# A change to a kernel

A Trainium2 kernel in Tile for eight cores. Each change is traced through the code before it is run; then its result is given, and at the end why.

## The inputs

From the reference program:

~~~python
kernel_name = 'mk_vit_tower_d1_tok_img768_r4_7cfedf'
~~~

The reference program's inputs, by name, type and shape, before any split over the cores:

~~~text
x: bfloat16 [64, 12, 224, 224]
L0_tok_channel_weights: bfloat16 [12, 192]
L0_attn_w_qkv: bfloat16 [192, 576]
L0_attn_w_proj: bfloat16 [192, 192]
L0_attn_b_proj: bfloat16 [192]
L0_ffn_router_w: bfloat16 [8, 192]
L0_ffn_w1: bfloat16 [8, 192, 768]
L0_ffn_b1: bfloat16 [8, 768]
L0_ffn_w2: bfloat16 [8, 768, 192]
L0_ffn_b2: bfloat16 [8, 192]
~~~

## The kernel

This version passes the check below.

~~~python
import numpy as np
import concourse.bass as bass
import concourse.tile as tile
from concourse import mybir
from concourse.libnrt import PhysicalAddress, get_dma_mask_from_physical, logical_to_physical_core_id
F32 = mybir.dt.float32
BF = mybir.dt.bfloat16
U32 = mybir.dt.uint32
I32 = mybir.dt.int32
ALU = mybir.AluOpType
ACTF = mybir.ActivationFunctionType
AX = mybir.AxisListType
NB = 8
P = 98
NH, D, C = 12, 16, 192
E, FF = 8, 768
CAP = 13 * 128
NT = 32
ROW = 98
NTOK = 2 * P * NB
WS = 1152
def input_shard_spec():
    return {"x": (("core_a", "core_b", "hbm"), None, None, None)}
def _consts():
    bf = np.zeros((128, 128 + 98 + 128 + 128), np.float32)
    bf[:, 0:128] = np.eye(128)
    bf[:98, 128:226] = np.triu(np.ones((98, 98)), 1)
    bf[:, 226:354] = 1.0
    bf[0, 354:482] = 1.0
    f = np.zeros((128, 14 * 3 + 1 + 8 + 8 + 13 + 32 + 1 + 2), np.float32)
    p = np.arange(128)[:, None]
    m = (p % 14 == np.arange(14)[None]).astype(np.float32)
    f[:, 0:14] = m
    f[:, 14:28] = m * (p < 56)
    f[:, 28:42] = m * (p >= 56)
    f[:, 42] = (np.arange(128) % 32 == 16)
    f[:, 43:51] = np.arange(8)
    f[:, 51:59] = np.arange(8) * CAP
    f[:, 59:72] = np.arange(13) * 128
    f[:, 72:104] = np.arange(32)
    f[:, 104] = np.arange(128)
    f[:, 105:107] = -0.5
    ids = np.zeros((128, NB * 4 + 1), np.int32)
    for b in range(NB):
        for u in range(2):
            for k in range(2):
                ids[:98, b * 4 + u * 2 + k] = 2 * (b * 196 + 2 * np.arange(98) + u) + k
    ids[:, NB * 4] = 2 * NTOK + np.arange(128)
    return bf, f, ids
def kernel(tc, ins, outs):
    nc = tc.nc
    out = outs[0]
    x = ins["x"]
    cw = ins["L0_tok_channel_weights"]
    wqkv, wproj, bproj = ins["L0_attn_w_qkv"], ins["L0_attn_w_proj"], ins["L0_attn_b_proj"]
    rw, w1, b1, w2, b2 = (ins["L0_ffn_" + n] for n in ("router_w", "w1", "b1", "w2", "b2"))
    Xd = nc.dram_tensor("xdisp", [E * CAP, ROW], U32, kind="Internal")
    Yd = nc.dram_tensor("ydisp", [2 * NTOK + 128, C], BF, kind="Internal")
    cb, cf, ci = _consts()
    cb_d, cf_d, ci_d = nc.inline_tensor(cb, "cst_b"), nc.inline_tensor(cf, "cst_f"), nc.inline_tensor(ci, "cst_i")
    const = tc.sbuf_pool(name="const", bufs=1)
    with const as cp:
        cbt = cp.tile([128, cb.shape[1]], BF, name="cbt")
        nc.gpsimd.dma_start(cbt[:], cb_d[:, :])
        cft = cp.tile([128, cf.shape[1]], F32, name="cft")
        nc.scalar.dma_start(out=cft[:], in_=cf_d[:, :])
        cit = cp.tile([128, ci.shape[1]], I32, name="cit")
        nc.scalar.dma_start(out=cit[:], in_=ci_d[:, :])
        ident, ltri, ones, sel0 = cbt[:, 0:128], cbt[:, 128:226], cbt[:, 226:354], cbt[:, 354:482]
        masks = {"A": cft[:, 0:14], "Be": cft[:, 14:28], "Bo": cft[:, 28:42]}
        onerow, iota8, ecap, iota13, iota32, iotap = (
            cft[:, 42:43], cft[:, 43:51], cft[:, 51:59], cft[:, 59:72], cft[:, 72:104], cft[:, 104:105])
        mhalf = cft[:, 105:107]
        zt = cp.tile([128, 13 * ROW], U32, name="zt")
        nc.gpsimd.memset(zt[:], 0)
        for e in range(E):
            nc.gpsimd.dma_start(out=Xd[e * CAP:(e + 1) * CAP, :].rearrange("(p t) c -> p (t c)", p=128), in_=zt[:])
        cwx = cp.tile([112, 3, C], BF, name="cwx")
        def cw_rows(c0, n):
            return cw[c0:c0 + n, :].unsqueeze(1).to_broadcast([n, 14, C])
        nc.scalar.dma_start(out=cwx[0:112, 0, :], in_=cw_rows(0, 8))
        nc.scalar.dma_start(out=cwx[0:56, 1, :], in_=cw_rows(8, 4))
        nc.scalar.dma_start(out=cwx[56:112, 1, :], in_=cw_rows(0, 4))
        nc.scalar.dma_start(out=cwx[0:112, 2, :], in_=cw_rows(4, 8))
        wq_s = cp.tile([96, 2, 576], BF, name="wq_s")
        nc.scalar.dma_start(out=wq_s[:], in_=wqkv[:, :].rearrange("(e p) n -> p e n", e=2))
        wqk = cp.tile([96, 2, 2, 3, 4, 32], BF, name="wqk")
        nc.gpsimd.memset(wqk[:], 0.0)
        for e in range(2):
            for q in range(2):
                nc.vector.tensor_scalar(
                    out=wqk[:, e, q, :, :, 0:16],
                    in0=wq_s[:, e, q * 192:(q + 1) * 192].rearrange("p (g s d) -> p g s d", g=3, s=4),
                    scalar1=0.25 if q == 0 else 1.0, scalar2=None, op0=ALU.mult)
        wpj = cp.tile([97, 2, C], BF, name="wpj")
        nc.scalar.dma_start(out=wpj[0:96, :, :], in_=wproj[:, :].rearrange("(e p) n -> p e n", e=2))
        nc.scalar.dma_start(out=wpj[96:97, 0, :], in_=bproj[:].unsqueeze(0))
        rwt_s = cp.tile([8, C], BF, name="rwt_s")
        nc.scalar.dma_start(out=rwt_s[:], in_=rw[:, :])
        rwt = cp.tile([96, 2, 8], BF, name="rwt")
        w1A = cp.tile([97, E, WS], BF, name="w1A")
        w1B = cp.tile([96, E, WS], BF, name="w1B")
        w2s = cp.tile([128, E, WS], BF, name="w2s")
        b2s = cp.tile([128, E, WS], BF, name="b2s") if False else None
        b2t = cp.tile([128, E * C], BF, name="b2t")
        h2 = cp.tile([P, NB, 2, C], F32, name="h2")
        Vp = [cp.tile([P, 2, NH, 17], BF, name=f"Vp{i}") for i in range(2)]
        atT = [cp.tile([97, 2, 196], BF, name=f"atT{i}") for i in range(2)]
        xgT = [cp.tile([97, 2, 128], BF, name=f"xgT{i}") for i in range(3)]
        for i in range(2):
            nc.gpsimd.memset(Vp[i][:, :, :, 16:17], 1.0)
            nc.gpsimd.memset(atT[i][96:97, :, :], 1.0)
        for i in range(3):
            nc.gpsimd.memset(xgT[i][96:97, :, :], 1.0)
        nc.gpsimd.memset(b2t[:], 0.0)
        S = cp.tile([P, 8], BF, name="S")
        nc.vector.memset(S[:], 0.0)
        xr = x[:, :, :, :].rearrange("b c (i k) w -> (b c i) (k w)", k=16)
        with tc.sbuf_pool(name="xp", bufs=5) as xp, \
                tc.sbuf_pool(name="wk", bufs=2) as wk, \
                tc.sbuf_pool(name="pl", bufs=4) as plp, \
                tc.psum_pool(name="ppp", bufs=1) as ppp, \
                tc.psum_pool(name="scp", bufs=2) as scp, \
                tc.psum_pool(name="mp", bufs=3) as mp:
            ps = mp.tile([96, 2, 8], BF, tag="m", name="rwps")
            for e in range(2):
                nc.tensor.transpose(out=ps[:, e, :], in_=rwt_s[:, e * 96:(e + 1) * 96], identity=ident[:8, :8])
            nc.vector.tensor_copy(rwt[:], ps[:])
            pooled = {}
            def pool_tile(t):
                xt = xp.tile([112, 3584], BF, tag="x", name="xt")
                nc.sync.dma_start(out=xt[:], in_=xr[112 * t:112 * (t + 1), :])
                pp = ppp.tile([112, 224], F32, tag="pp", name="pp")
                for kh in range(16):
                    nc.tensor.matmul(pp[:], lhsT=ident[:112, :112], rhs=xt[:, kh * 224:(kh + 1) * 224],
                                     start=kh == 0, stop=kh == 15)
                pt = plp.tile([112, 14], F32, tag="pt", name="pt")
                nc.vector.tensor_reduce(out=pt[:], in_=pp[:].rearrange("p (j k) -> p j k", k=16),
                                        axis=AX.X, op=ALU.add)
                pooled[t] = pt
            def layernorm(src, dst_of, tag):
                st = wk.tile([P, 2, 6], F32, tag=tag + "st", name="st")
                mv = wk.tile([P, 2, 2], F32, tag=tag + "mv", name="mv")
                rs = wk.tile([P, 2], F32, tag=tag + "rs", name="rs")
                for u in range(2):
                    nc.vector.bn_stats(out=st[:, u, :], in_=src[:, u, :])
                    nc.vector.bn_aggr(out=mv[:, u, :], in_=st[:, u, :])
                nc.vector.tensor_scalar(out=rs[:], in0=mv[:, :, 1], scalar1=1e-5, scalar2=None, op0=ALU.add)
                nc.gpsimd.tensor_tensor(out=rs[:], in0=rs[:], in1=mhalf[:P, :], op=ALU.pow)
                for u in range(2):
                    nc.vector.tensor_scalar(out=dst_of(u), in0=src[:, u, :], scalar1=mv[:, u, 0:1],
                                            scalar2=rs[:, u:u + 1], op0=ALU.subtract, op1=ALU.mult)
            def transpose_tokens(src_of, dst):
                pt_ = mp.tile([96, 2, 196], BF, tag="m", name="tps")
                for u in range(2):
                    for e in range(2):
                        nc.tensor.transpose(out=pt_[:, e, u * P:(u + 1) * P], in_=src_of(u, e),
                                            identity=ident[:P, :P])
                nc.scalar.activation(out=dst, in_=pt_[:], func=ACTF.Copy)
            def image(b):
                if b % 2 == 0:
                    t0 = 3 * (b // 2)
                    pool_tile(t0)
                    pool_tile(t0 + 1)
                    parts = [(t0, "A", 0), (t0 + 1, "Be", 1)]
                else:
                    t0 = 3 * (b // 2)
                    pool_tile(t0 + 2)
                    parts = [(t0 + 1, "Bo", 1), (t0 + 2, "A", 2)]
                hps = mp.tile([P, 2, C], F32, tag="m", name="hps")
                p3s = []
                for (t, mk, wi) in parts:
                    p3 = wk.tile([112, 14, 14], BF, tag=f"p3{len(p3s)}", name="p3")
                    nc.gpsimd.tensor_tensor(
                        out=p3[:], in0=pooled[t][:].unsqueeze(1).to_broadcast([112, 14, 14]),
                        in1=masks[mk][:112, :].unsqueeze(2).to_broadcast([112, 14, 14]), op=ALU.mult)
                    p3s.append((p3, wi))
                for u in range(2):
                    for i, (p3, wi) in enumerate(p3s):
                        lt = p3[:].rearrange("p i j -> p (i j)").rearrange("p (n u) -> p u n", u=2)
                        nc.tensor.matmul(hps[:, u, :], lhsT=lt[:, u, :], rhs=cwx[:, wi, :], start=i == 0, stop=i == 1)
                hs = wk.tile([P, 2, C], F32, tag="hs", name="hs")
                nc.scalar.activation(out=hs[:], in_=hps[:], func=ACTF.Copy)
                xn = wk.tile([P, 2, C], BF, tag="xn", name="xn")
                layernorm(hps, lambda u: xn[:, u, :], "a")
                xnT = wk.tile([96, 2, 196], BF, tag="xnT", name="xnT")
                transpose_tokens(lambda u, e: xn[:, u, e * 96:(e + 1) * 96], xnT[:])
                qks = []
                for g in range(3):
                    qp = mp.tile([128, 2, 196], F32, tag="m", name="qp")
                    for q in range(2):
                        for e in range(2):
                            nc.tensor.matmul(qp[:, q, :], lhsT=wqk[:, e, q, g, :, :].rearrange("p s d -> p (s d)"),
                                             rhs=xnT[:, e, :], start=e == 0, stop=e == 1)
                    qk = wk.tile([128, 2, 196], BF, tag=f"qk{g}", name="qk")
                    nc.vector.tensor_scalar(out=qk[:], in0=qp[:], scalar1=onerow, scalar2=None, op0=ALU.add)
                    qks.append(qk)
                vps = mp.tile([P, 2, C], F32, tag="m", name="vps")
                for u in range(2):
                    for e in range(2):
                        nc.tensor.matmul(vps[:, u, :], lhsT=xnT[:, e, u * P:(u + 1) * P], rhs=wq_s[:, e, 384:576],
                                         start=e == 0, stop=e == 1)
                vp = Vp[b % 2]
                nc.scalar.activation(out=vp[:, :, :, 0:16], in_=vps[:].rearrange("p u (h d) -> p u h d", h=NH),
                                     func=ACTF.Copy)
                pts = []
                for g in range(3):
                    sc = [scp.tile([P, 2, 512], F32, tag="sc", name="sc") for _ in range(2)]
                    for kt in range(2):
                        for s in range(4):
                            nc.tensor.matmul(sc[s // 2][:, s % 2, kt * 196:(kt + 1) * 196],
                                             lhsT=qks[g][32 * s:32 * s + 32, 1, kt * P:(kt + 1) * P],
                                             rhs=qks[g][32 * s:32 * s + 32, 0, :], start=True, stop=True)
                    pt = wk.tile([P, 4, 392], BF, tag=f"P{g}", name="pt")
                    nc.scalar.activation(out=pt[:, 0:2, :], in_=sc[0][:, :, 0:392], func=ACTF.Square)
                    if g == 0:
                        nc.scalar.activation(out=pt[:, 2:4, :], in_=sc[1][:, :, 0:392], func=ACTF.Square)
                    else:
                        sb = wk.tile([P, 2, 392], BF, tag="sb", name="sb")
                        nc.vector.tensor_copy(sb[:], sc[1][:, :, 0:392])
                        nc.vector.tensor_tensor(out=pt[:, 2:4, :], in0=sb[:], in1=sb[:], op=ALU.mult)
                    pts.append(pt)
                av = mp.tile([P, 2, 204], F32, tag="m", name="av")
                for u in range(2):
                    for kt in range(2):
                        nc.tensor.matmul(av[:, u, :], lhsT=ones[:P, :P], rhs=vp[:, kt, :, :].rearrange("p h d -> p (h d)"),
                                         start=kt == 0, stop=False, skip_group_check=True)
                    for h in range(NH):
                        for kt in range(2):
                            nc.tensor.matmul(av[:, u, h * 17:(h + 1) * 17],
                                             lhsT=pts[h // 4][:, h % 4, kt * 196 + u * P:kt * 196 + (u + 1) * P],
                                             rhs=vp[:, kt, h, :], start=False, stop=(h == NH - 1 and kt == 1),
                                             skip_group_check=True)
                avv = av[:].rearrange("p u (h d) -> p (u h) d", d=17)
                rec = wk.tile([P, 24], F32, tag="rec", name="rec")
                nc.vector.reciprocal(rec[:], avv[:, :, 16])
                at = wk.tile([P, 2, C], BF, tag="at", name="at")
                nc.vector.tensor_tensor(out=at[:].rearrange("p u (h d) -> p (u h) d", h=NH), in0=avv[:, :, 0:16],
                                        in1=rec[:].unsqueeze(2).to_broadcast([P, 24, 16]), op=ALU.mult)
                aT = atT[b % 2]
                transpose_tokens(lambda u, e: at[:, u, e * 96:(e + 1) * 96], aT[0:96, :, :])
                pj = mp.tile([P, 2, C], F32, tag="m", name="pj")
                for u in range(2):
                    nc.tensor.matmul(pj[:, u, :], lhsT=aT[0:97, 0, u * P:(u + 1) * P], rhs=wpj[0:97, 0, :], start=True, stop=False)
                    nc.tensor.matmul(pj[:, u, :], lhsT=aT[0:96, 1, u * P:(u + 1) * P], rhs=wpj[0:96, 1, :], start=False, stop=True)
                nc.vector.tensor_tensor(out=h2[:, b, :, :], in0=pj[:], in1=hs[:], op=ALU.add)
                xw32 = wk.tile([P, 2, 2, ROW], U32, tag="xw", name="xw")
                xw = xw32[:].bitcast(BF)
                layernorm(h2[:, b, :, :], lambda u: xw[:, u, 0, 0:C], "b")
                nc.gpsimd.tensor_copy(xw[:, :, 1, 0:C], xw[:, :, 0, 0:C])
                x2T = wk.tile([96, 2, 196], BF, tag="x2T", name="x2T")
                transpose_tokens(lambda u, e: xw[:, u, 0, e * 96:(e + 1) * 96], x2T[:])
                lg = mp.tile([P, 2, 8], F32, tag="m", name="lg")
                for u in range(2):
                    for e in range(2):
                        nc.tensor.matmul(lg[:, u, :], lhsT=x2T[:, e, u * P:(u + 1) * P], rhs=rwt[:, e, :], start=e == 0, stop=e == 1)
                ls = wk.tile([P, 2, 8], F32, tag="ls", name="ls")
                nc.vector.tensor_copy(ls[:], lg[:])
                mx = wk.tile([P, 2, 8], F32, tag="mx", name="mx")
                ix = wk.tile([P, 2, 8], U32, tag="ix", name="ix")
                for u in range(2):
                    nc.vector.max(out=mx[:, u, :], in_=ls[:, u, :])
                    nc.vector.max_index(out=ix[:, u, :], in_max=mx[:, u, :], in_values=ls[:, u, :])
                ef = wk.tile([P, 2, 2], F32, tag="ef", name="ef")
                nc.vector.tensor_copy(ef[:], ix[:, :, 0:2])
                oh = wk.tile([P, 4, 8], F32, tag="oh", name="oh")
                nc.vector.tensor_tensor(out=oh[:], in0=iota8[:P, :].unsqueeze(1).to_broadcast([P, 4, 8]),
                                        in1=ef[:].rearrange("p u k -> p (u k)").unsqueeze(2).to_broadcast([P, 4, 8]),
                                        op=ALU.is_equal)
                oc = wk.tile([P, 2, 8], BF, tag="oc", name="oc")
                ohv = oh[:].rearrange("p (u k) e -> p u k e", k=2)
                nc.vector.tensor_tensor(out=oc[:], in0=ohv[:, :, 0, :], in1=ohv[:, :, 1, :], op=ALU.add)
                rk = mp.tile([P, 2, 8], F32, tag="m", name="rk")
                nc.tensor.matmul(rk[:, 0, :], lhsT=ltri[:P, :P], rhs=oc[:, 0, :], start=True, stop=False)
                nc.tensor.matmul(rk[:, 0, :], lhsT=ones[:P, :P], rhs=S[:], start=False, stop=True)
                nc.tensor.matmul(rk[:, 1, :], lhsT=ltri[:P, :P], rhs=oc[:, 1, :], start=True, stop=False)
                nc.tensor.matmul(rk[:, 1, :], lhsT=ones[:P, :P], rhs=oc[:, 0, :], start=False, stop=False)
                nc.tensor.matmul(rk[:, 1, :], lhsT=ones[:P, :P], rhs=S[:], start=False, stop=True)
                nc.vector.tensor_tensor(out=S[:], in0=S[:], in1=oc[:, 0, :], op=ALU.add)
                nc.vector.tensor_tensor(out=S[:], in0=S[:], in1=oc[:, 1, :], op=ALU.add)
                rr = wk.tile([P, 2, 8], F32, tag="rr", name="rr")
                nc.vector.tensor_tensor(out=rr[:], in0=rk[:], in1=ecap[:P, :].unsqueeze(1).to_broadcast([P, 2, 8]), op=ALU.add)
                pm = wk.tile([P, 2, 2, 8], F32, tag="pm", name="pm")
                nc.vector.tensor_tensor(out=pm[:], in0=ohv, in1=rr[:].unsqueeze(2).to_broadcast([P, 2, 2, 8]), op=ALU.mult)
                pos = wk.tile([P, 4], F32, tag="pos", name="pos")
                nc.vector.tensor_reduce(out=pos[:], in_=pm[:].rearrange("p u k e -> p (u k) e"), axis=AX.X, op=ALU.add)
                posi = wk.tile([P, 4], U32, tag="posi", name="posi")
                nc.vector.tensor_copy(posi[:], pos[:])
                gd = wk.tile([P, 2], F32, tag="gd", name="gd")
                nc.vector.tensor_tensor(out=gd[:], in0=mx[:, :, 0], in1=mx[:, :, 1], op=ALU.subtract)
                th = wk.tile([P, 2], F32, tag="th", name="th")
                nc.scalar.activation(out=th[:], in_=gd[:], func=ACTF.Tanh, scale=0.5)
                for k in range(2):
                    nc.vector.tensor_scalar(out=xw32[:, :, k, 97].bitcast(F32), in0=th[:],
                                            scalar1=0.5 if k == 0 else -0.5, scalar2=0.5, op0=ALU.mult, op1=ALU.add)
                nc.gpsimd.tensor_copy(xw32[:, :, :, 96].bitcast(I32),
                                      cit[:P, b * 4:b * 4 + 4].rearrange("p (u k) -> p u k", u=2))
                for u in range(2):
                    for k in range(2):
                        j = u * 2 + k
                        nc.gpsimd.indirect_dma_start(
                            out=Xd[:, :], out_offset=bass.IndirectOffsetOnAxis(ap=posi[:, j:j + 1], axis=0),
                            in_=xw32[:, u, k, :], in_offset=None)
            for b in range(NB):
                image(b)
                if b == 1:
                    nc.scalar.dma_start(out=w1A[0:96, :, 0:FF], in_=w1[:, 0:96, :].rearrange("e c f -> c e f"))
                    nc.scalar.dma_start(out=w1A[96:97, :, 0:FF], in_=b1[:, :].unsqueeze(0))
                    nc.scalar.dma_start(out=w1B[:, :, 0:FF], in_=w1[:, 96:192, :].rearrange("e c f -> c e f"))
                    for m2 in range(3):
                        nc.scalar.dma_start(
                            out=w2s[:, :, m2 * 384:(m2 + 1) * 384],
                            in_=w2[:, m2 * 256:(m2 + 1) * 256, :].rearrange("e (p r) c -> p e (r c)", r=2))
                    nc.scalar.dma_start(out=b2t[0:1, :], in_=b2[:, :].rearrange("e c -> (e c)").unsqueeze(0))
            cps = mp.tile([128, 8], F32, tag="m", name="cps")
            nc.tensor.matmul(cps[:], lhsT=ones[:P, :], rhs=S[:], start=True, stop=True)
            tb = cp.tile([128, 8 * 6 + 104 + 32 * 8 * 3 + 32 * 8], F32, name="tb")
            o = [0]
            def tt(*shape):
                n = int(np.prod(shape))
                ap = tb[:, o[0]:o[0] + n]
                o[0] += n
                return ap.rearrange("p (a b) -> p a b", b=shape[1]) if len(shape) == 2 else ap
            cnt, dcnt, ntl, tend, zer = tt(8), tt(8), tt(8), tt(8), tt(8)
            nc.vector.tensor_copy(cnt, cps[:])
            nc.vector.memset(zer, 0.0)
            gt = tt(8, 13)
            nc.vector.tensor_tensor(out=gt, in0=cnt.unsqueeze(2).to_broadcast([128, 8, 13]),
                                    in1=iota13.unsqueeze(1).to_broadcast([128, 8, 13]), op=ALU.is_gt)
            nc.vector.tensor_reduce(out=ntl, in_=gt, axis=AX.X, op=ALU.add)
            nc.vector.tensor_tensor_scan(out=tend, data0=ntl, data1=zer, initial=0.0, op0=ALU.add, op1=ALU.add)
            nc.vector.tensor_tensor(out=dcnt[:, 0:7], in0=cnt[:, 1:8], in1=cnt[:, 0:7], op=ALU.subtract)
            nc.vector.tensor_scalar(out=dcnt[:, 7:8], in0=cnt[:, 7:8], scalar1=-1.0, scalar2=None, op0=ALU.mult)
            G, Gn, Gd = tt(32, 8), tt(32, 8), tt(32, 8)
            nc.vector.tensor_tensor(out=G, in0=iota32.unsqueeze(2).to_broadcast([128, 32, 8]),
                                    in1=tend.unsqueeze(1).to_broadcast([128, 32, 8]), op=ALU.is_ge)
            nc.vector.tensor_tensor(out=Gn, in0=G, in1=ntl.unsqueeze(1).to_broadcast([128, 32, 8]), op=ALU.mult)
            nc.vector.tensor_tensor(out=Gd, in0=G, in1=dcnt.unsqueeze(1).to_broadcast([128, 32, 8]), op=ALU.mult)
            ej, ts, nd = tt(32), tt(32), tt(32)
            nc.vector.tensor_reduce(out=ej, in_=G, axis=AX.X, op=ALU.add)
            nc.vector.tensor_reduce(out=ts, in_=Gn, axis=AX.X, op=ALU.add)
            nc.vector.tensor_reduce(out=nd, in_=Gd, axis=AX.X, op=ALU.add)
            kj, nv, off = tt(32), tt(32), tt(32)
            nc.vector.tensor_tensor(out=kj, in0=iota32, in1=ts, op=ALU.subtract)
            nc.vector.scalar_tensor_tensor(out=nv, in0=kj, scalar=-128.0, in1=nd, op0=ALU.mult, op1=ALU.add)
            vm = cp.tile([128, 32], U32, name="vm")
            nvc = tt(32)
            nc.vector.tensor_scalar(out=nvc, in0=nv, scalar1=cnt[:, 0:1], scalar2=None, op0=ALU.add)
            nc.vector.tensor_tensor(out=vm[:], in0=nvc, in1=iotap.to_broadcast([128, 32]), op=ALU.is_gt)
            nc.vector.tensor_scalar(out=ej, in0=ej, scalar1=7.0, scalar2=None, op0=ALU.min)
            nc.vector.tensor_scalar(out=kj, in0=kj, scalar1=12.0, scalar2=128.0, op0=ALU.min, op1=ALU.mult)
            nc.vector.scalar_tensor_tensor(out=off, in0=ej, scalar=float(CAP), in1=kj, op0=ALU.mult, op1=ALU.add)
            offi = cp.tile([128, 32], I32, name="offi")
            nc.vector.tensor_copy(offi[:], off)
            ew = cp.tile([128, 64], I32, name="ew")
            ewv = ew[:].rearrange("p (j t) -> p j t", t=2)
            nc.vector.tensor_scalar(out=ewv[:, :, 0], in0=ej, scalar1=float(WS), scalar2=None, op0=ALU.mult)
            nc.vector.tensor_scalar(out=ewv[:, :, 1], in0=ej, scalar1=float(C), scalar2=None, op0=ALU.mult)
        with tc.sbuf_pool(name="ek", bufs=3) as ek, \
                tc.psum_pool(name="upp", bufs=2) as upp, \
                tc.psum_pool(name="tpp", bufs=2) as tpp, \
                tc.psum_pool(name="ypp", bufs=2) as ypp:
            w1Af = w1A[:].rearrange("p e f -> p (e f)")
            w1Bf = w1B[:].rearrange("p e f -> p (e f)")
            w2f = w2s[:].rearrange("p e f -> p (e f)")
            for j in range(NT):
                ro = nc.sync.value_load(offi[0:1, j:j + 1], min_val=0, max_val=(E - 1) * CAP + 12 * 128)
                xg32 = ek.tile([128, ROW], U32, tag="xg", name="xg")
                xg = xg32[:].bitcast(BF)
                nc.sync.dma_start(out=xg32[:], in_=Xd[bass.ds(ro, 128), :])
                ix = ek.tile([128, 1], U32, tag="yi", name="yi")
                nc.gpsimd.tensor_copy(ix[:].bitcast(I32), cit[:, NB * 4:NB * 4 + 1])
                nc.vector.copy_predicated(out=ix[:], mask=vm[:, j:j + 1], data=xg32[:, 96:97])
                tp = tpp.tile([96, 2, 128], BF, tag="t", name="tp")
                for e in range(2):
                    nc.tensor.transpose(out=tp[:, e, :], in_=xg[:, e * 96:(e + 1) * 96], identity=ident[:, :])
                xt = xgT[j % 3]
                nc.vector.tensor_copy(xt[0:96, :, :], tp[:])
                we = nc.tensor.value_load(ew[0:1, 2 * j:2 * j + 1], min_val=0, max_val=(E - 1) * WS)
                be = nc.tensor.value_load(ew[0:1, 2 * j + 1:2 * j + 2], min_val=0, max_val=(E - 1) * C)
                up = upp.tile([128, 6, 128], F32, tag="up", name="up")
                wa = w1Af[:, bass.ds(we, FF)].rearrange("p (a n r) -> p a r n", a=3, r=2)
                wb = w1Bf[:, bass.ds(we, FF)].rearrange("p (a n r) -> p a r n", a=3, r=2)
                for m in range(6):
                    nc.tensor.matmul(up[:, m, :], lhsT=wa[:, m // 2, m % 2, :], rhs=xt[0:97, 0, :], start=True, stop=False)
                    nc.tensor.matmul(up[:, m, :], lhsT=wb[:, m // 2, m % 2, :], rhs=xt[0:96, 1, :], start=False, stop=True)
                hT = ek.tile([128, 6, 128], BF, tag="hT", name="hT")
                nc.scalar.activation(out=hT[:], in_=up[:], func=ACTF.Gelu)
                yp = ypp.tile([128, C], F32, tag="y", name="yp")
                wd = w2f[:, bass.ds(we, WS)].rearrange("p (m c) -> p m c", c=C)
                nc.tensor.matmul(yp[:], lhsT=sel0, rhs=b2t[:, bass.ds(be, C)], start=True, stop=False)
                for m in range(6):
                    nc.tensor.matmul(yp[:], lhsT=hT[:, m, :], rhs=wd[:, m, :], start=False, stop=m == 5)
                ys = ek.tile([128, C], BF, tag="ys", name="ys")
                nc.vector.tensor_scalar(out=ys[:], in0=yp[:], scalar1=xg32[:, 97:98].bitcast(F32), scalar2=None, op0=ALU.mult)
                nc.gpsimd.indirect_dma_start(
                    out=Yd[:, :], out_offset=bass.IndirectOffsetOnAxis(ap=ix[:, 0:1], axis=0),
                    in_=ys[:], in_offset=None)
        with tc.sbuf_pool(name="fin", bufs=1) as fp:
            fin = fp.tile([P, NB, 2, C], BF, name="fin")
            every = fp.tile([P, 7, NB, 2 * C], BF, name="every")
            Yv = Yd[0:2 * NTOK, :].rearrange("(b p u k) c -> p b u k c", b=NB, u=2, k=2)
            for b in range(NB):
                yt = fp.tile([P, 2, 2, C], BF, name=f"yt{b}")
                nc.sync.dma_start(out=yt[:], in_=Yv[:, b])
                eng = nc.vector if b % 2 == 0 else nc.gpsimd
                tmp = fp.tile([P, 2, C], F32, name=f"tmp{b}")
                eng.tensor_tensor(out=tmp[:], in0=yt[:, :, 0, :], in1=yt[:, :, 1, :], op=ALU.add)
                eng.tensor_tensor(out=fin[:, b], in0=tmp[:], in1=h2[:, b], op=ALU.add)
            og = out[:, :, :].rearrange("(r b) (p u) e -> r p b (u e)", r=8, u=2)
            fv = fin[:].rearrange("p b u c -> p b (u c)")
            with tc.collective(replica_groups=[list(range(8))], shared_outs=[every[:]], sems=1) as cc:
                (recv,) = cc.sems
                for arm in tc.SwitchCoreId([mybir.EngineType.Pool, mybir.EngineType.SP]):
                    r = arm.logical % 8
                    base = arm.logical - r
                    p0 = PhysicalAddress.from_phys(logical_to_physical_core_id(base, arm.node_id_4), node_id=arm.node_id_4)
                    if r == 0:
                        cc.wait_entry_barrier(synchronizes=[every[:]])
                        tot = 0
                        for s in range(1, 8):
                            mk = get_dma_mask_from_physical(logical_to_physical_core_id(base + s, arm.node_id_4), p0.phys)
                            tot += bin(mk).count("1")
                        cc.wait_inc(recv, tot, acquire=[every[:]])
                        nc.sync.dma_start(out=og[0], in_=fv)
                        for s in range(1, 8):
                            nc.sync.dma_start(out=og[s], in_=every[:, s - 1])
                    else:
                        mk = get_dma_mask_from_physical(arm.pa.phys, p0.phys)
                        cc.remote_dma(every[:, r - 1], fv, remote_sem=recv, pid=p0.pnc, routing_id=p0.rid, dma_engine_mask=mk)
~~~

## The check

Each version is built for the chip and then run in the instruction-level simulator with its race detector on. The run must end, and the outputs must be finite and agree with the reference within bounds. A version can fail by a data race, a semaphore race, a deadlock, NaN or inf, wrong values, a read of memory that it has not written, or a refusal by the build. The simulator fills memory that was never written with NaN and refuses most reads of bytes that still belong to an earlier tile. Tile gives a tile its slot at its first write; tiles of one tag take their slots in the order in which the code first writes them, while other ready work may be reordered; a deadlock over slots is found when the kernel is built.

## Change 1, to the kernel above

~~~diff
--- before.py
+++ after.py
@@ -56,6 +56,7 @@
     rw, w1, b1, w2, b2 = (ins["L0_ffn_" + n] for n in ("router_w", "w1", "b1", "w2", "b2"))
     Xd = nc.dram_tensor("xdisp", [E * CAP, ROW], U32, kind="Internal")
     Yd = nc.dram_tensor("ydisp", [2 * NTOK + 128, C], BF, kind="Internal")
+    xsc, ysc = [], []
     cb, cf, ci = _consts()
     cb_d, cf_d, ci_d = nc.inline_tensor(cb, "cst_b"), nc.inline_tensor(cf, "cst_f"), nc.inline_tensor(ci, "cst_i")
     const = tc.sbuf_pool(name="const", bufs=1)
@@ -298,9 +299,12 @@
                 for u in range(2):
                     for k in range(2):
                         j = u * 2 + k
-                        nc.gpsimd.indirect_dma_start(
+                        sct = nc.gpsimd.indirect_dma_start(
                             out=Xd[:, :], out_offset=bass.IndirectOffsetOnAxis(ap=posi[:, j:j + 1], axis=0),
                             in_=xw32[:, u, k, :], in_offset=None)
+                        for o_ in xsc:
+                            tc.declare_no_dep(sct.ins, o_.ins, reason="rows of distinct slots")
+                        xsc.append(sct)
             for b in range(NB):
                 image(b)
                 if b == 1:
@@ -393,9 +397,12 @@
                     nc.tensor.matmul(yp[:], lhsT=hT[:, m, :], rhs=wd[:, m, :], start=False, stop=m == 5)
                 ys = ek.tile([128, C], BF, tag="ys", name="ys")
                 nc.vector.tensor_scalar(out=ys[:], in0=yp[:], scalar1=xg32[:, 97:98].bitcast(F32), scalar2=None, op0=ALU.mult)
-                nc.gpsimd.indirect_dma_start(
+                sct = nc.gpsimd.indirect_dma_start(
                     out=Yd[:, :], out_offset=bass.IndirectOffsetOnAxis(ap=ix[:, 0:1], axis=0),
                     in_=ys[:], in_offset=None)
+                for o_ in ysc:
+                    tc.declare_no_dep(sct.ins, o_.ins, reason="rows of distinct slots")
+                ysc.append(sct)
         with tc.sbuf_pool(name="fin", bufs=1) as fp:
             fin = fp.tile([P, NB, 2, C], BF, name="fin")
             every = fp.tile([P, 7, NB, 2 * C], BF, name="every")
~~~

### Trace

1. The hunks.
 - Hunk 1 adds two Python lists, `xsc, ysc`. No tile, bank or semaphore is touched.
 - Hunk 2 names each dispatch scatter into `Xd` as `sct` and calls `tc.declare_no_dep` against every earlier one. There are 8 images × 4 = 32 scatters of 98 rows.
 - Hunk 3 does the same for the `NT = 32` combine scatters into `Yd`, 128 rows each.
 - Shapes, tags, engines, indices and operands are unchanged.

2. Name check. `xsc` is filled inside `image`, a closure that only calls `append`, so no rebinding occurs. `sct.ins` needs the call to return an instruction handle; the code of the builder is not printed. `o_` does not shadow the list `o`.

3. Are the `Xd` rows distinct? `pos` picks, through `ohv`, `rk + ecap` of one expert. For u=0, `rk` is the strict lower count `ltri` of `oc[:,0]` plus `ones` × `S`. For u=1 it adds all of `oc[:, 0, :]`. `S` then grows by both. Image 0 starts at `S = 0`, and image 4 sees every choice of images 0 to 3. A token's two choices are distinct experts, barring ties. Each (expert, rank) pair is thus handed out once, and two scatters meet only if a count exceeds CAP = 1664. Total choices are 3136 over 8 experts, mean 392. Dropping the write-write edges here is justified by the indices.

4. What else did those edges order? The zero fill of `Xd` from `zt` precedes the scatters; those are not in `xsc`, so their edges stay. The gather `in_=Xd[bass.ds(ro, 128), :]` comes after all 32 scatters. Its read edges are not named in the declarations. Whether the tracker keeps an edge to each writer once they are no longer chained is not printed. The source tile `xw` has bufs=2, so image 2's first write of it waits for image 0's four reads. That release is unaffected.

5. Are the `Yd` rows distinct? For valid rows, `copy_predicated` puts column 96 of the dispatched row into `ix`: `2 * (b * 196 + 2 * p + u) + k`, unique over 0 to 3135. For rows where `vm` is 0, `ix` keeps `cit[:, NB * 4]`, which is `2 * NTOK + np.arange(128)`, that is 3136 + p. That value does not depend on j. So partition p of every tile where it is invalid names the same row 3136 + p.

6. Do such tiles come close together? Tile counts are the sum of ceil(cnt/128). With 3136 choices (24.5 tiles) the sum is at least 25 and at most 32 by rounding, around 28 or 29 for ordinary counts. For a tile past the end, `G` is 1 for all 8 experts, `nd` is −cnt[0], and `nv` + cnt[0] is −128·kj ≤ 0, so `vm` is 0 on all 128 partitions. With 28 real tiles, j = 28, 29, 30 and 31 each write all 128 dump rows. Tile 27, expert 7's partial tile, also writes the upper ones.

7. Does another line order j = 30 against j = 31? `ys` and `yi` have bufs=3, so the `ys` write of j = 31 waits for scatter 28 only; scatters 29 and 30 may be in flight. Early trips agree: scatter 3 waits for scatter 0 through its slot, but not for 1 or 2. Both DMAs are issued from the GpSimd queue. The Trainium skill says two DMAs through the same engine or queue are not ordered, and the writes of a later one may land before those of an earlier one; only the completion semaphore orders them. The removed edge was that wait. So rows 3136 to 3263 have two unordered writers, with different values from `ys`.

8. Does the dump area matter to the numbers? `Yv = Yd[0:2 * NTOK, :]` never reads it, so output values are unaffected. Overlapping unordered writes are still a race on DRAM, and the stated reason "rows of distinct slots" is false for these rows. Whether the detector honours the declaration or compares actual rows is not printed.

9. Remaining: the `Yv[:, b]` reads are not among the declared pairs, as in step 4. Space and PSUM are unchanged. No wait cycle appears, since only edges are removed.

10. Weighing: `Xd` closes through the ranks. The `Yd` dump rows do not close: tail tiles two or fewer apart write identical rows with nothing between them. Values would stay right, so the expected failure is a write-write data race. The chief doubt is whether the declaration, or the shared queue, silences the detector.

Verdict before the run: it fails with a data race (chance of passing: 39 in 100).

### Result

The version failed with a data race.

~~~text
concourse.bass_interp.WorkerRaceCondition: Worker process crashed during simulation: 1 (exit code 1), 2 (exit code 1), 3 (exit code 1), 4 (exit code 1), 5 (exit code 1), 6 (exit code 1), 7 (exit code 1), 8 (exit code 1)
Worker 1 raised bass_rust.RaceCondition: Single-core race (core 0)
WRITE(ydisp) without proper synchronization with prior op WRITE(ydisp) that updates DMASW6_88 to 144, but this WRITE only waited on DMASW6_88 >= 128. Both are SDMA packets (numbered per (queue, engine) ring, over the whole run, in the order their producers registered them): prior is packet #70 on SWDGE queue 0 (qPoolDynamic) engine 0; current is packet #71 on SWDGE queue 0 (qPoolDynamic) engine 0: same ring (engine 0), but no packet from #70 up to (not including) #71 carries DMB or WB, and a bit on the later packet itself orders nothing before it. Remedy: DMB or WB on the earlier packet (or on [cut]
Prior Instruction I-4345 :  PL DMACopy wait:S[DVE_88]>=461 out=[dt.bfloat16@ydisp_set:[[192, 3264], [1, 192]]] in=[dt.bfloat16@ys_4341_set:[[192, 128], [1, 192]], dt.uint32@yi_4293_set:[[1, 128], [1, 1]], R[Pool_last_index_4343]] queue=qPoolDynamic mode=Copy oob_is_err=True cce_op=AluOpType.bypass single_packet=False ant_dge_precooked=False  update:S[DMASW6_88]+=16 layer=timed_kernel
Current Instruction I-4409 :  PL DMACopy wait:S[DVE_88]>=464 out=[dt.bfloat16@ydisp_set:[[192, 3264], [1, 192]]] in=[dt.bfloat16@ys_4405_set:[[192, 128], [1, 192]], dt.uint32@yi_4357_set:[[1, 128], [1, 1]], R[Pool_last_index_4407]] queue=qPoolDynamic mode=Copy oob_is_err=True cce_op=AluOpType.bypass single_packet=False ant_dge_precooked=False  update:S[DMASW7_88]+=16 layer=timed_kernel
~~~

## Trying a fix

Steps 5 to 7 found it: prior I-4345 and current I-4409 both write `ydisp` dump rows. The current write waited for `DMASW6_88` at 128, while the prior's completion makes 144. Each trip needs its own 128 dump rows; `Xd` rows are already distinct.

~~~diff
--- before.py
+++ after.py
@@ -41,10 +41,10 @@
     f[:, 104] = np.arange(128)
     f[:, 105:107] = -0.5
-    ids = np.zeros((128, NB * 4 + 1), np.int32)
+    ids = np.zeros((128, NB * 4 + NT), np.int32)
     for b in range(NB):
         for u in range(2):
             for k in range(2):
                 ids[:98, b * 4 + u * 2 + k] = 2 * (b * 196 + 2 * np.arange(98) + u) + k
-    ids[:, NB * 4] = 2 * NTOK + np.arange(128)
+    ids[:, NB * 4:] = 2 * NTOK + 128 * np.arange(NT)[None] + np.arange(128)[:, None]
     return bf, f, ids
 def kernel(tc, ins, outs):
@@ -56,5 +56,5 @@
     rw, w1, b1, w2, b2 = (ins["L0_ffn_" + n] for n in ("router_w", "w1", "b1", "w2", "b2"))
     Xd = nc.dram_tensor("xdisp", [E * CAP, ROW], U32, kind="Internal")
-    Yd = nc.dram_tensor("ydisp", [2 * NTOK + 128, C], BF, kind="Internal")
+    Yd = nc.dram_tensor("ydisp", [2 * NTOK + NT * 128, C], BF, kind="Internal")
     xsc, ysc = [], []
     cb, cf, ci = _consts()
@@ -374,5 +374,5 @@
                 nc.sync.dma_start(out=xg32[:], in_=Xd[bass.ds(ro, 128), :])
                 ix = ek.tile([128, 1], U32, tag="yi", name="yi")
-                nc.gpsimd.tensor_copy(ix[:].bitcast(I32), cit[:, NB * 4:NB * 4 + 1])
+                nc.gpsimd.tensor_copy(ix[:].bitcast(I32), cit[:, NB * 4 + j:NB * 4 + j + 1])
                 nc.vector.copy_predicated(out=ix[:], mask=vm[:, j:j + 1], data=xg32[:, 96:97])
                 tp = tpp.tile([96, 2, 128], BF, tag="t", name="tp")
~~~

Trip j dumps into rows 3136 + 128·j + p, the last being 7231 in a tensor of 7232 rows, so no two scatters share a row and the declared reason holds. `cit` grows by 124 bytes per partition, which fits. The remaining risk is the `Yv` reads, which must still wait for every scatter; the matching `Xd` gathers ran before the reported race without a message. Chance of passing: 90 in 100.

The patched version passed the check.

The run confirms that dump rows kept apart by trip close the race with every `declare_no_dep` left in place; the patched version was not run on a chip. The patch cures the fault and adds no wait. It gives up only 3968 more rows of `Yd` and 31 more columns of `cit`. "Each trip needs its own 128 dump rows" is too strong: by the `bufs=3` slots, three ranges chosen by `j % 3` should also do (not run).

## Why change 1 failed

Two writes may lose their mutual edge only if their rows are disjoint on every path of the index, the masked-off one included, or if something else orders them. The Trainium skill's page "DMA: Bandwidth & Descriptors" says that one engine or queue does not order two DMAs; a completion semaphore does. Before change 1, Tile's write-after-write edge on `Yd` supplied that wait.

On a chip the same writes are unordered, as the DMA page says of one queue. But `Yv = Yd[0:2 * NTOK, :]` never reads rows from 3136 on, so the output keeps its values: only the checker objects (not run).

The trace in hindsight. The forecast before the first run was right, and by the real cause. Steps 5 and 7 decided it, and both hold: the dump row does not depend on `j`, and `bufs=3` leaves neighbouring scatters in flight. The 28 real tiles of step 6 were an assumed count, since the routing is not printed.

The failing run settles the doubts of steps 8 and 10: neither the declaration nor the shared queue silences the detector. The patched version keeps every `declare_no_dep`, so the doubts of steps 2, 4 and 9 about the handle and the later reads of `Xd` and `Yd` did not become faults in the simulator.

To carry over. When a change declares indirect scatters independent because their rows are distinct, check the fallback index of masked-off rows too: a shared dump row needs either the ordering or separate ranges for scatters that can be in flight together.
